# A change to a kernel

A Trainium2 kernel in raw Bass. Each change is traced through the code before it is run; then its result is given, and at the end why.

## The inputs

The reference program's inputs, by name, type and shape:

~~~text
x: float32 [8, 1024, 64]
adj: float32 [1024, 1024]
L0_gnn_H: float32 [1024, 64]
L0_gnn_W: float32 [64, 64]
L0_gnn_W_ind: float32 [64, 64]
L0_gnn_a_node: float32 [64]
L0_gnn_a_gn: float32 [64]
L0_gnn_a_ge: float32 [64]
L0_gnn_fcW: float32 [64, 128]
L0_gnn_fcb: float32 [128]
L0_gnn_av: float32 [128]
L1_gnn_node_embeddings: float32 [1024, 16]
L1_gnn_Wq: float32 [64, 64]
L1_gnn_bq: float32 [64]
L1_gnn_Wk: float32 [64, 64]
L1_gnn_bk: float32 [64]
L1_gnn_Wv: float32 [64, 64]
L2_gnn_embedding: float32 [1024, 16]
L2_gnn_weight: float32 [16, 3, 64, 64]
L2_gnn_bias: float32 [16, 64]
L3_gnn_net_params: float32 [8192]
~~~

## The kernel

This version passes the check below. Parts that the changes do not touch are left out, as marked.

~~~python
from contextlib import ExitStack
import concourse.bass as bass
from concourse import mybir
F32 = mybir.dt.float32
F32R = mybir.dt.float32r
BF16 = mybir.dt.bfloat16
I32 = mybir.dt.int32
ALU = mybir.AluOpType
ACT = mybir.ActivationFunctionType
AX = mybir.AxisListType
P = 128
B = 8
N = 1024
F = 64
E = 64
NT = N // P
BP = B // 2
BF = B * F
HALF = N // 2
# ... lines 20 to 42 left out
W_EARLY = W_A16 + F * BP
W_FC = W_EARLY
W_FCB = W_FC + 2 * P
W_AV = W_FCB + 1
W_GE = W_AV + 1
# ... lines 48 to 54 stand in the diff
    ctx = ExitStack()
    with ctx:
        def sb(name, shape, dt=F32):
            return ctx.enter_context(nc.sbuf_tensor(name, shape, dt))
        stage_sems = []
        def sem(name):
            stage_sems.append(nc.alloc_semaphore(name))
            return stage_sems[-1]
# ... lines 63 to 66 left out
        PS = ctx.enter_context(nc.psum_tensor("PS", [P, 8, 512], F32))
# ... lines 68 to 70 left out
        WT = sb("WT", [P, WW])
        SLOT = NT * BF
        SLOTS_IN_ARENA = 7
        arena_at = -(-nc.sbuf_base // 32) * 32
        arena = sb("arena", [P, SLOTS_IN_ARENA * SLOT])
        def rounded(name, column, shape):
            n = 1
            for k in shape[1:]:
                n *= k
            assert column + n <= SLOTS_IN_ARENA * SLOT
            return nc.alloc_sbuf_tensor_at(name, shape, F32R, offset=arena_at + 4 * column)
        def node_major(slot):
            return arena[:, slot * SLOT:(slot + 1) * SLOT].rearrange("p (t c) -> p t c", t=NT)
        def feature_major(slot):
            return arena[:, slot * SLOT:(slot + 1) * SLOT].rearrange("p (q n) -> p q n", q=BP)
        ident = CN[:, C_ID:C_ID + P]
        ones = CN[:, C_ONE:C_ONE + P]
        def bits(ap):
            return ap.bitcast(F32)
        def wt(at, n, rows=P):
            return WT[0:rows, at:at + n]
        def tile(t):
            return slice(t * P, (t + 1) * P)
# ... lines 94 to 113 left out
        def norm_scales(dve, n, at=0, sign=0.5):
            g = slice(at, at + n)
            even, odd = LN_ST[:, g, 1], LN_ST[:, g, 4]
            a, b, v, m = (t[:, g] for t in (LN_A, LN_B, LN_V, LN_M))
            dve.tensor_tensor(m, even, odd, ALU.add)
            dve.tensor_tensor(v, LN_ST[:, g, 2], LN_ST[:, g, 5], ALU.add)
            link(dve, dve.tensor_tensor(a, even, odd, ALU.subtract))
            link(dve, dve.scalar_tensor_tensor(b, a, 16.0, a, ALU.mult, ALU.mult))
            dve.tensor_scalar(m, m, sign, None, ALU.mult)
            link(dve, dve.tensor_tensor(v, v, b, ALU.add))
            dve.tensor_scalar(v, v, 1.0 / F, EPS, ALU.mult, ALU.add).then_inc(ln_var, 1)
# ... lines 125 to 131 left out
        def norm_apply(engine, x, n_at, tiles, graphs, centre=ALU.subtract):
# ... lines 133 to 153 left out
        XWH = rounded("XWH", 5 * SLOT, [P, NT, BF])
        XWL = rounded("XWL", 6 * SLOT, [P, NT, BF])
        IND = node_major(3)
        RAW = arena[:, 3 * SLOT:4 * SLOT].rearrange("p (r n) -> p r n", n=N)
        EX = feature_major(1)
        ET = arena[:, 6 * SLOT:7 * SLOT].rearrange("p (t q c) -> p t q c", t=NT, q=BP)
        ROWS = 2 * B
        SC = arena[0:F, 5 * SLOT:5 * SLOT + N]
        LK = arena[0:F, 5 * SLOT + N:5 * SLOT + 2 * N]
        maskT = arena[64:128, 4 * SLOT:4 * SLOT + N]
        TERMS = rounded("TERMS", 4 * SLOT + N, [P, N])
        PICK = rounded("PICK", 5 * SLOT + 2 * N, [P, BF])
        WS = arena[:, 5 * SLOT + 2 * N + BF:5 * SLOT + 2 * N + BF + BP * F].rearrange("p (q c) -> p q c", c=F)
        eff = arena[:, 4 * SLOT + 2 * N:4 * SLOT + 2 * N + NT * E]
        P1 = arena[:, 4 * SLOT + 2 * N + NT * E:4 * SLOT + 3 * N].rearrange("p (t e) -> p t e", e=E)
        LOT, HIT = (arena[:, 4 * SLOT + 3 * N + i * NT * (ROUNDS + 1):4 * SLOT + 3 * N + (i + 1) * NT * (ROUNDS + 1)]
                    for i in range(2))
        hN = arena[:, 4 * SLOT + 3 * N:4 * SLOT + 3 * N + NT * E].rearrange("p (t e) -> p t e", e=E)
        limN = arena[:, 4 * SLOT + 3 * N + NT * E:5 * SLOT].rearrange("p (t e) -> p t e", e=E)
# ... lines 173 to 200 left out
        spare = sb("spare", [P, 2 * N + BF])
# ... lines 202 to 204 left out
        consts_in, early_in, weights_in, x_in, hT_in, hN_in, one_ready = (
            sem(s) for s in ("consts_in", "early_in", "weights_in", "x_in", "hT_in", "hN_in", "one_ready"))
        xT_in = [sem(f"xT_in{q}") for q in range(BP)]
        adj_in = [sem(f"adj_in{i}") for i in range(4)]
        adjh_ready, adjl_ready, rest_seen, rest_ready, xwh_ready = (
            sem(s) for s in ("adjh_ready", "adjl_ready", "rest_seen", "rest_ready", "xwh_ready"))
        h_ready, h_out, xw_ready, xw_out = sem("h_ready"), sem("h_out"), sem("xw_ready"), sem("xw_out")
        pick_ready, mask_ready, ws_ready, ws_out = sem("pick_ready"), sem("mask_ready"), sem("ws_ready"), sem("ws_out")
        sc_ready, sc_out, lk_out, high_out, low_out, lg_in, ex_max, ex_done = (
            sem(s) for s in ("sc_ready", "sc_out", "lk_out", "high_out", "low_out", "lg_in", "ex_max", "ex_done"))
        hg_ready, hg_out = sem("hg_ready"), sem("hg_out")
        ind_ready, deg_ready, diag_ready, rdg_ready, ind_out = (
            sem(s) for s in ("ind_ready", "deg_ready", "diag_ready", "rdg_ready", "ind_out"))
        et_ready, et_outA, et_outD = sem("et_ready"), sem("et_outA"), sem("et_outD")
        rz_ready, agg_ready, agg_out, aex_done, he_ready = (
            sem(s) for s in ("rz_ready", "agg_ready", "agg_out", "aex_done", "he_ready"))
        heT_ready, heT_out, fce_ready, the_done, se_ready, sm_ready, seB_ready, seB_out = (
            sem(s) for s in ("heT_ready", "heT_out", "fce_ready", "the_done", "se_ready", "sm_ready", "seB_ready", "seB_out"))
        zero_set, dstep, degT_ready, kq_ready, first_ready, sl, agbd_ready, hm_ready = (
            sem(s) for s in ("zero_set", "dstep", "degT_ready", "kq_ready", "first_ready", "sl", "agbd_ready", "hm_ready"))
# ... lines 225 to 249 left out
        fold_ready, agh_ready, agl_ready, agn_ready, hph_ready, hpl_ready = (
            sem(s) for s in ("fold_ready", "agh_ready", "agl_ready", "agn_ready", "hph_ready", "hpl_ready"))
        ns_half, ns_ready, r_ready, nt_ready, nst_out, est_ready, sT_ready, self_ready, nsg_ready, selg_ready, small_ready = (
            sem(s) for s in ("ns_half", "ns_ready", "r_ready", "nt_ready", "nst_out", "est_ready", "sT_ready", "self_ready",
                             "nsg_ready", "selg_ready", "small_ready"))
        ts_ready, lg_ready, thh_ready, xc_ready, be_ready, cc_ready, gath_ready, m_ready, z_ready, e_ready, t_ready, w_ready = (
            sem(s) for s in ("ts_ready", "lg_ready", "thh_ready", "xc_ready", "be_ready", "cc_ready", "gath_ready", "m_ready",
                             "z_ready", "e_ready", "t_ready", "w_ready"))
        acc_done, acc_out, rn_ready, g_done = (sem(s) for s in ("acc_done", "acc_out", "rn_ready", "g_done"))
# ... lines 259 to 278 left out
        with nc.Block() as block:
            @block.sync
            def _(sp):
                for q in range(BP):
                    sp.dma_start(XT[:, q, :], x_tr[q * P:(q + 1) * P, :]).then_inc(xT_in[q], 16)
                sp.dma_start(hN, h_nat.rearrange("(t p) e -> p t e", p=P)).then_inc(hN_in, 16)
                for t in range(NT):
                    if t >= 4:
                        sp.wait_ge(adjl_ready, t - 3)
                    sp.dma_start(RAW[:, t % 4, :], adj_tr[t * P:(t + 1) * P, :]).then_inc(adj_in[t % 4], 16)
                sp.wait_ge(ind_ready, NT)
                sp.dma_start(XN.rearrange("p t (b f) -> p t b f", f=F),
                             x_nat.rearrange("(t p) b f -> p t b f", p=P)).then_inc(x_in, 16)
                sp.wait_ge(x_in, 16)
            @block.gpsimd
            def _(pool):
# ... lines 295 to 300 left out
                for t in range(NT):
                    pool.wait_ge(adj_in[t % 4], 16 * (t // 4 + 1))
                    pool.wait_ge(adjh_ready, t + 1)
                    pool.tensor_tensor(ADJL[:, t, :], RAW[:, t % 4, :], bits(ADJH[:, t, :]), ALU.subtract).then_inc(adjl_ready, 1)
                def low(t):
                    pool.wait_ge(hph_ready, t + 1)
                    pool.tensor_tensor(HPL[:, t, :], HP[:, t, :], bits(HPH[:, t, :]), ALU.subtract).then_inc(hpl_ready, 1)
# ... lines 308 to 331 left out
            def _(act):
                act.dma_start(WT[:, 0:W_EARLY], weights[:, 0:W_EARLY]).then_inc(early_in, 16)
                act.dma_start(maskT, h_tr).then_inc(hT_in, 16)
                act.dma_start(CN[:, :], consts).then_inc(consts_in, 16)
                act.dma_start(WT[:, W_EARLY:WW], weights[:, W_EARLY:WW]).then_inc(weights_in, 16)
# ... lines 337 to 339 left out
                def h_copy(t):
                    act.wait_ge(h_ready, t + 1)
                    act.activation(HP[:, t, :], PS[:, 2 + t % 2, :], ACT.Copy, bias=1.0).then_inc(h_out, 1)
# ... lines 343 to 346 left out
                def turned_copy(q):
                    act.wait_ge(et_ready, TURNS.index(q) + 1)
# ... lines 349 to 353 left out
                def scores_copy(half):
                    act.wait_ge(sc_ready, half + 1)
                    act.activation(SC[:, half * HALF:(half + 1) * HALF], PS[0:F, half, :], ACT.Copy).then_inc(sc_out, 1)
# ... lines 357 to 404 left out
                act.activation(AEX[:, :, :], AG[:, :, :], ACT.Exp, bias=CN[:, C_M1:C_M1 + 1]).then_inc(aex_done, 1)
# ... lines 406 to 414 left out
                for par in range(2):
                    act.activation(THE[:, par:BP:2, :], PS[:, 6 + par, 2 * P:4 * P].rearrange("p (a c) -> p a c", c=P), ACT.Tanh,
                                   bias=wt(W_FCB, 1)).then_inc(the_done, 1)
# ... lines 418 to 429 left out
                def sigmoid():
                    act.activation(BE[:, :, :], TH[:, :, :], ACT.Copy, scale=0.5, bias=0.5).then_inc(be_ready, 1)
# ... lines 432 to 439 left out
                act.activation(AGM1[:, :], bits(AGS[:, :]), ACT.Copy, scale=-1.0).then_inc(agn_ready, 1)
# ... lines 441 to 455 left out
                for t in range(NT):
                    with act.Fori(first[t], first[t + 1]) as j:
                        def grow(c):
                            act.wait_ge(z_ready, CHUNKS * j + (c + 1))
                            act.activation(S1[:, c, :], S0[:, c, :], ACT.Exp, bias=CN[:, C_M1:C_M1 + 1]).then_inc(e_ready, 1)
# ... lines 461 to 485 left out
            def _(dve):
# ... lines 487 to 494 left out
                def xw_low(t):
                    dve.wait_ge(xwh_ready, t + 1)
                    dve.tensor_tensor(XWL[:, t, :], PS[:, xw_bank(t), :], bits(XWH[:, t, :]), ALU.subtract).then_inc(xw_out, 1)
# ... lines 498 to 501 left out
                def turned_copy(q):
                    dve.wait_ge(et_ready, TURNS.index(q) + 1)
# ... lines 504 to 517 left out
                for half in range(2):
                    s = slice(half * HALF, (half + 1) * HALF)
                    dve.wait_ge(high_out, half + 1)
                    dve.tensor_tensor(TERMS[32:48, s], LK[32:48, s], bits(TERMS[32:48, s]), ALU.subtract).then_inc(low_out, 1)
# ... lines 522 to 583 left out
                dve.scalar_tensor_tensor(degE[:, :], none[:, :], float(E), degH[:, :], ALU.mult, ALU.add).then_inc(degT_ready, 1)
# ... lines 585 to 587 left out
                dve.tensor_reduce(rdg[:, :], DIAG, AX.X, ALU.add).then_inc(diag_ready, 1)
# ... lines 589 to 601 left out
                dve.tensor_reduce(kq[:, :], kst[:, :], AX.X, ALU.add).then_inc(kq_ready, 1)
# ... lines 603 to 622 left out
                for t in range(NT):
# ... lines 624 to 626 left out
                    if t == 2:
                        dve.wait_ge(agh_ready, 1)
                        dve.tensor_tensor(AGS[64:128, :], PS[64:128, 7, :], bits(AGS[64:128, :]), ALU.subtract).then_inc(agl_ready, 1)
# ... lines 630 to 637 left out
                for t in range(NT):
                    with dve.Fori(first[t], first[t + 1]) as j:
# ... lines 640 to 645 left out
                        def shift(c, nth):
                            dve.wait_ge(m_ready, CHUNKS * j + nth)
                            dve.tensor_tensor(S0[:, c, :], S0[:, c, :], PS[:, 2 + bank_of[c], :], ALU.add).then_inc(z_ready, 1)
# ... lines 649 to 682 left out
            def _(pe):
                def h_part(t, q):
                    return pe.matmul(PS[:, 2 + t % 2, tile(q)], XT[:, q, tile(t)], wt(W_H, P), start=True, stop=True)
                def node_scores():
                    pe.wait_ge(early_in, 16)
                    pe.matmul(PS[:, 7, 0:BP * F], wt(W_HT, P), wt(W_A16, BP * F), start=True, stop=True).then_inc(ws_ready, 1)
# ... lines 689 to 800 left out
                for q in range(BP):
                    ins = pe.matmul(PS[:, 6 + q % 2, 2 * P + q // 2 * P:3 * P + q // 2 * P], wt(W_FC + (q % 2) * P, P), HET[:, q // 2, :], start=True, stop=True)
# ... lines 803 to 807 left out
                for q in range(BP):
                    ins = pe.matmul(PS[:, 5, q:q + 1], THE[:, q, :], wt(W_AV, 1), start=True, stop=True)
# ... lines 810 to 828 left out
                def small_sums(t):
                    for c in range(CHUNKS):
                        acc = PS[:, 5, SMALL_AT + 17 * c:SMALL_AT + 17 * c + 17]
                        pe.matmul(acc, bits(SELF[:, c, :]), SM[:, :], start=True, stop=False, skip_group_check=True)
# ... lines 833 to 902 left out
        TNH = arena[:, 2 * SLOT:3 * SLOT].rearrange("p (s w b n) -> p s w b n", s=2, w=2, n=HALF)
        KP = sb("KP", [P, BP, NT, 2])
        ft_ready, ft_out, fc_ready, tn_done, th_diff, av_done, kap_ready, kap_scaled, ig_ready, ig_scaled, gx_last = (
            sem(s) for s in ("ft_ready", "ft_out", "fc_ready", "tn_done", "th_diff", "av_done", "kap_ready", "kap_scaled",
                             "ig_ready", "ig_scaled", "gx_last"))
        xr_ready, x1_shift, x1_centredP, x1_centredD, x1_doneP, x1_doneD, x1_doneA = (
            sem(s) for s in ("xr_ready", "x1_shift", "x1_centredP", "x1_centredD", "x1_doneP", "x1_doneD", "x1_doneA"))
# ... lines 910 to 915 left out
        def gate_banks(kind, i):
            at = 2 * (pairs_of_banks.index((kind, i)) % 3)
            return PS[:, at:at + 2, :]
        def x1_norm(engine, q, first, tiles):
            return norm_apply(engine, X1[:, first:first + tiles, tile(q)], 2 * NT * q + 2 * first, tiles, 2, ALU.add)
        BY_POOL, BY_DVE = 4, 2
        BY_ACT = NT - BY_POOL - BY_DVE
        X1T = feature_major(0)
# ... lines 924 to 934 stand in the diff
                  for i in range(3)]
        NMX, ZZ, RZ = SMALLS
# ... lines 937 to 945 stand in the diff
        LAG = 2
# ... lines 947 to 959 stand in the diff
            return PS[:, at:at + 2, :]
        def v_banks(q):
            at = (4, 6, 6, 6)[q]
            return PS[:, at:at + 2, :]
        W01F = arena[:, SLOT:SLOT + D * F]
        W2F = arena[:, SLOT + D * F:SLOT + 2 * D * F]
        EB = arena[0:D, SLOT + 2 * D * F:SLOT + 2 * D * F + N + F]
        BO = sb("BO", [P, NT, F])
        w_in, eb_in, bo_ready, bo_out = (sem(s) for s in ("w_in", "eb_in", "bo_ready", "bo_out"))
# ... lines 969 to 984 stand in the diff
                sp.dma_start(W01F, w01).then_inc(w_in, 16)
            @block.tensor
            def _(pe):
                rest = pe.value_load(has_rest[0:1, 0:1], min_val=0, max_val=1)
                def gate_free(kind, i):
                    at = pairs_of_banks.index((kind, i))
                    if at >= 3:
                        was, j = pairs_of_banks[at - 3]
                        pe.wait_ge(ft_out if was == "turn" else tn_done, j + 1)
# ... lines 994 to 999 left out
                def hidden(u):
# ... lines 1001 to 1003 left out
                    for par in range(2):
                        r = slice(64 * par, 64 * par + 64)
                        ins = pe.matmul(gate_banks("hidden", u)[:, par, :], WT[r, W_FC + par * P:W_FC + (par + 1) * P],
                                        FT[r, 2 * w + q % 2, half * HALF:(half + 1) * HALF], start=True, stop=True)
                    ins.then_inc(fc_ready, 1)
                def score(q, half):
# ... lines 1010 to 1012 left out
                    for t in range(4):
                        for par in range(2):
                            at = 2 * (4 * half + t) + par
                            ins = pe.matmul(PS[:, 6 + q % 2, at:at + 1], TNH[:, (2 * q + half) % 2, 1, par, tile(t)], wt(W_AV, 1),
# ... lines 1017 to 1032 left out
                def values_of(q):
# ... lines 1034 to 1040 left out
                    for t in range(NT):
                        if t == NT // 2 and q == BP - 1:
                            pe.wait_ge(xT1_outD, 1)
                        ins = pe.matmul(v_banks(q)[:, t // 4, (t % 4) * P:(t % 4 + 1) * P], X1T[:, q, tile(t)], wt(W_V, P),
# ... lines 1045 to 1056 left out
                        if half:
                            score(q, 0)
                        elif q >= 1:
                            score(q - 1, 1)
                turn_x1(0)
                score(BP - 1, 1)
# ... lines 1063 to 1088 stand in the diff
                project(0)
                for q in range(2, BP):
                    turn_x1(q)
                    values_of(q)
# ... lines 1093 to 1117 stand in the diff
                    q, m = i // NT, i % NT
                    pe.wait_ge(avn_ready, i + 1)
                    if m == 0:
                        if q >= 1:
                            pe.wait_ge(o_copied, q)
# ... lines 1123 to 1125 left out
                    for half in range(2):
                        c = slice(half * HALF, (half + 1) * HALF)
                        for par in range(2):
                            r = slice(64 * par, 64 * par + 64)
                            ins = pe.matmul(PS[r, 6 + half, :], AVN[:, i % RING, par, :], EF[2 * (i % RING) + par][:, c],
                                            start=(m == 0), stop=(m == NT - 1), skip_group_check=True)
                    ins.then_inc(pv_done, 1)
                def turn_back(q):
                    banks_free("T", q)
                    pe.wait_ge(o_copied, q + 1)
                    back = banks("T", q)
                    for t in range(NT):
                        ins = pe.transpose(back[:, t // 4, (t % 4) * P:(t % 4 + 1) * P], OT[q % 2][:, tile(t)], ident)
                    ins.then_inc(oT_ready, 1)
                for i in range(PAIRS + LAG):
# ... lines 1141 to 1148 stand in the diff
                        turn_back(q - 1)
                turn_back(BP - 1)
                pe.wait_ge(eb_in, 16)
                pe.wait_ge(o_copied, BP)
                for t in range(NT):
# ... lines 1154 to 1156 left out
            def _(act):
                def features_out(i):
# ... lines 1159 to 1161 left out
                    act.activation(FT[:, 2 * (i % 2) + i // 2 % 2, :], gate_banks("turn", i).rearrange("p a n -> p (a n)"), ACT.Copy,
                                   bias=-1.0).then_inc(ft_out, 1)
                def bent(u):
# ... lines 1165 to 1168 left out
                    act.activation(TNH[:, (2 * q + half) % 2, w, :, :], gate_banks("hidden", u), ACT.Tanh,
                                   bias=wt(W_FCB, 1)).then_inc(tn_done, 1)
# ... lines 1171 to 1174 left out
                def x1_apply(q):
                    act.wait_ge(x1_shift, q + 1)
                    for t in range(NT - BY_ACT, NT):
                        for par in range(2):
                            g = 2 * NT * q + 2 * t + par
                            x = X1[:, t, (2 * q + par) * F:(2 * q + par + 1) * F]
                            ins = act.activation(x, x, ACT.Identity, bias=LN_B[:, g:g + 1], scale=LN_Y[:, g:g + 1])
# ... lines 1182 to 1194 left out
                def turned(q):
                    act.wait_ge(xT1_ready, q + 1)
                    if q < BP - 1:
                        act.activation(X1T[:, q, :], turned_banks(q).rearrange("p a n -> p (a n)"), ACT.Copy).then_inc(xT1_outA, 1)
                    else:
                        act.activation(X1T[:, q, 0:HALF], turned_banks(q)[:, 0, :], ACT.Copy).then_inc(xT1_outA, 1)
# ... lines 1201 to 1213 left out
                x1_apply(BP - 2)
                high_values(1)
                turned(2)
                x1_apply(BP - 1)
                high_values(2)
# ... lines 1219 to 1232 stand in the diff
                    act.wait_ge(pv_done, NT * (q + 1))
                    if q >= 2:
                        act.wait_ge(oT_ready, q - 1)
                    act.activation(OT[q % 2], PS[:, 6:8, :].rearrange("p a c -> p (a c)"), ACT.Copy).then_inc(o_copied, 1)
                for i in range(PAIRS):
                    q, m = i // NT, i % NT
                    if m == LAG and q >= 1:
                        sums_out(q - 1)
                    if i >= RING:
                        act.wait_ge(pv_done, i - RING + 1)
                    for par in range(2):
# ... lines 1244 to 1251 stand in the diff
            @block.gpsimd
            def _(pool):
                def difference(q):
                    pool.wait_ge(ft_ready, 2 * q + 2)
                    pool.tensor_tensor(X1[:, :, tile(q)], IND[:, :, tile(q)], GN[:, :, tile(q)], ALU.subtract).then_inc(ig_ready, 1)
                def x1_apply(q):
                    g = slice(2 * NT * q, 2 * NT * (q + 1))
# ... lines 1259 to 1265 left out
                pool.tensor_tensor(XN[:, NT - 1, :], XN[:, NT - 1, :], GN[:, NT - 1, :], ALU.add).then_inc(gx_last, 1)
# ... lines 1267 to 1303 left out
            def _(dve):
                def difference(q, half):
                    s = (2 * q + half) % 2
                    dve.wait_ge(tn_done, 4 * q + 2 * half + 2)
                    dve.tensor_tensor(TNH[:, s, 1, :, :], TNH[:, s, 1, :, :], TNH[:, s, 0, :, :], ALU.subtract).then_inc(th_diff, 1)
                def mixed(q):
                    x = X1[:, :, tile(q)]
                    dve.wait_ge(kap_ready, q + 1)
                    dve.tensor_scalar(KP[:, q, :, :], KP[:, q, :, :], 0.5, 0.5, ALU.mult, ALU.add).then_inc(kap_scaled, 1)
# ... lines 1313 to 1318 left out
                    dve.tensor_tensor(x, x, XN[:, :, tile(q)], ALU.add).then_inc(xr_ready, 1)
# ... lines 1320 to 1343 left out
                def low_values(q):
                    for part in range(1 if q < BP - 1 else 2):
# ... lines 1346 to 1349 left out
                        dve.tensor_tensor(y, v.rearrange("p a (t c) -> p (a t) c", c=P), bits(x), ALU.subtract).then_inc(v_out, 1)
                low_values(0)
                low_values(1)
                normalise(BP - 1)
                low_values(2)
                dve.wait_ge(xT1_ready, BP + 1)
# ... lines 1356 to 1367 stand in the diff
                    dve.wait_ge(oT_ready, q + 1)
                    dve.scalar_tensor_tensor(X1[:, :, tile(q)], banks("T", q).rearrange("p a (t c) -> p (a t) c", c=P), 0.0,
                                             X1[:, :, tile(q)], ALU.max, ALU.add).then_inc(o_out, 1)
                def statistics(q, part):
                    dve.wait_ge(o_out, q + 1)
                    first = 2 * NT * q
                    norm_stats(dve, lambda i: X1[:, (i - first) // 2, (2 * q + i % 2) * F:(2 * q + i % 2 + 1) * F],
                               range(first + 4 * part, first + 4 * part + 4))
                def norm_pair(q):
                    norm_scales(dve, 2 * NT, 2 * NT * q)
# ... lines 1378 to 1395 stand in the diff
                        if m == 0:
                            statistics(q - 2, 3)
                        if m == 1:
                            norm_pair(q - 2)
                norm_pair(BP - 2)
                residual(BP - 1)
# ... lines 1402 to 1412 left out
        XX = spare[:, 0:N].rearrange("p (b k f) -> p b k f", b=B, f=F)
        ZH = rounded("ZH", 5 * SLOT, [P, NT, BF])
        ZL = rounded("ZL", 6 * SLOT, [P, NT, BF])
        AH = rounded("AH", 0, [P, NT, BF])
        AL = rounded("AL", SLOT, [P, NT, BF])
        GH = rounded("GH", 5 * SLOT, [P, BP, N])
        GL = rounded("GL", 6 * SLOT, [P, BP, N])
        WH = rounded("WH", 2 * SLOT, [P, 2, D * F])
        WL = rounded("WL", 2 * SLOT + 2 * D * F, [P, 2, D * F])
        KH = rounded("KH", 0, [P, 2, B, P])
        KL = rounded("KL", 2 * B * P, [P, 2, B, P])
        NH = rounded("NH", 4 * SLOT, [P, NT, BF])
        NL = rounded("NL", SLOT, [P, NT, BF])
        w_diff, wh_ready, wl_ready, x3_init = (sem(s) for s in ("w_diff", "wh_ready", "wl_ready", "x3_init"))
        z_h, z_l, a1_ready, a1_out, a_h, a_l, a2_ready, g_h, g_l = (
            sem(s) for s in ("z_h", "z_l", "a1_ready", "a1_out", "a_h", "a_l", "a2_ready", "g_h", "g_l"))
        kT_ready, k_raw, k_h, k_l, y_ready, acc_step, sy_ready, yp_step, x3_sum = (
            sem(s) for s in ("kT_ready", "k_raw", "k_h", "k_l", "y_ready", "acc_step", "sy_ready", "yp_step", "x3_sum"))
        shift_ready, x3_done, n_h, n_l = (sem(s) for s in ("shift_ready", "x3_done", "n_h", "n_l"))
        xx_ready = sem("xx_ready")
# ... lines 1433 to 1437 left out
        SY = spare[:, N:2 * N].rearrange("p (i c) -> p i c", i=SYS)
        YP = [AGBD[:, :, :].rearrange("p b f -> p (b f)"), spare[:, 2 * N:2 * N + BF]]
# ... lines 1440 to 1443 left out
        def four_banks(t, j):
            at = 4 * (j % 2)
            return slice(at, at + 4)
        turn_banks = slice(2, 4)
        RAWK = XX[:, :, :, :].rearrange("p b k f -> p b (k f)")
        def four(g):
            return slice(g * 4 * F, (g + 1) * 4 * F)
# ... lines 1451 to 1457 left out
        lt_ready, lt_out, z_r, z1_h, z1_l, z2_out, x4_centredP, x4_centredD, x4_doneP, x4_doneD, stored = (
            sem(s) for s in ("lt_ready", "lt_out", "z_r", "z1_h", "z1_l", "z2_out", "x4_centredP", "x4_centredD",
# ... lines 1460 to 1466 left out
        def two_banks(kind, u):
            at = 2 * (layers.index((kind, u)) % 4)
# ... lines 1469 to 1471 left out
        def x4_norm(engine, q, half):
            return norm_apply(engine, X4[:, 4 * half:4 * half + 4, tile(q)], 2 * NT * q + 8 * half, 4, 2, ALU.add)
        x4_doneA, x4_shift = sem("x4_doneA"), sem("x4_shift")
        with nc.Block() as block:
            @block.sync
            def _(sp):
                def normalised(q):
                    if q == 0:
                        sp.wait_ge(x4_doneP, 1)
                        sp.wait_ge(x4_doneD, 1)
                    if q == 1:
                        sp.wait_ge(x4_doneP, 2)
                        sp.wait_ge(x4_doneA, NT)
                    if q == 2:
                        sp.wait_ge(x4_doneA, 3 * NT)
                    if q == 3:
                        sp.wait_ge(x4_doneP, 3)
                        sp.wait_ge(x4_doneD, 2)
                for b in range(B):
                    if b % 2 == 0:
                        normalised(b // 2)
                    sp.dma_start(out[b].rearrange("(t p) f -> p t f", p=P), X4[:, :, b * F:(b + 1) * F]).then_inc(stored, 16)
                sp.wait_ge(stored, 16 * B)
            @block.gpsimd
            def _(pool):
                pool.wait_ge(w_in, 32)
                pool.tensor_tensor(W01F[0:F, :], W01F[0:F, :], W2F[0:F, :], ALU.subtract).then_inc(w_diff, 1)
# ... lines 1499 to 1502 left out
                for k, w in ((0, W01F), (1, W2F)):
                    pool.tensor_tensor(WL[:, k, :], w, bits(WH[:, k, :]), ALU.subtract).then_inc(wl_ready, 1)
                def init(t):
                    pool.wait_ge(xx_ready, 2 * t + 2)
                    pool.tensor_tensor(groups(X3[:, t, :]), groups(X2[:, t, :]),
                                       BO[:, t:t + 1, :].broadcast_to([P, B, F]), ALU.add).then_inc(x3_init, 1)
                def low_parts(t):
                    pool.wait_ge(k_h, t + 1)
                    pool.tensor_tensor(KL[:, t % 2, :, :], RAWK, bits(KH[:, t % 2, :, :]), ALU.subtract).then_inc(k_l, 1)
# ... lines 1512 to 1524 left out
                def combine(t):
                    pool.wait_ge(acc_step, DV * unit(t + 1, 0))
                    pool.wait_ge(yp_step, yp_steps(2 * DA * 2 * (t + 1) - 1))
                    pool.tensor_tensor(X3[:, t, :], X3[:, t, :], YP[t % 2], ALU.add).then_inc(x3_sum, 1)
# ... lines 1529 to 1560 left out
            def _(act):
# ... lines 1562 to 1586 left out
                def scaled(t, j):
                    u = unit(t, j)
                    act.wait_ge(acc_step, DV * (u + 1))
                    for d in range(DV, DH):
# ... lines 1591 to 1594 left out
                        act.activation(groups(SY[:, n % SYS, :]), PS[:, four_banks(t, j), d * F:(d + 1) * F], ACT.Copy,
                                       scale=WT[:, e:e + 1]).then_inc(sy_ready, 1)
                def apply_norm(i, k, n):
                    act.wait_ge(shift_ready, i + 1)
                    for g in range(B * NORMS[i][0] + k, B * NORMS[i][0] + k + n):
                        x = X3[:, g // B, (g % B) * F:(g % B + 1) * F]
                        act.activation(x, x, ACT.Identity, bias=LN_B[:, g:g + 1], scale=LN_Y[:, g:g + 1]).then_inc(x3_done, 1)
# ... lines 1602 to 1632 left out
                def x4_apply(q, first, n):
                    act.wait_ge(x4_shift, q)
                    for i in range(first, first + n):
                        g = 2 * NT * q + i
                        x = X4[:, i // 2, (2 * q + i % 2) * F:(2 * q + i % 2 + 1) * F]
                        act.activation(x, x, ACT.Identity, bias=LN_B[:, g:g + 1], scale=LN_Y[:, g:g + 1]).then_inc(x4_doneA, 1)
# ... lines 1639 to 1647 left out
            def _(dve):
                for t in range(NT):
                    dve.wait_ge(z_h, t + 1)
                    dve.tensor_tensor(ZL[:, t, :], X2[:, t, :], bits(ZH[:, t, :]), ALU.subtract).then_inc(z_l, 1)
                dve.wait_ge(wl_ready, 2)
                for t in range(NT):
                    dve.wait_ge(a_h, t + 1)
                    dve.tensor_tensor(AL[:, t, :], XA[:, t, :], bits(AH[:, t, :]), ALU.subtract).then_inc(a_l, 1)
                for i in range(2 * BP):
                    dve.wait_ge(g_h, i + 1)
                    c = slice((i % 2) * HALF, (i % 2 + 1) * HALF)
                    dve.scalar_tensor_tensor(GL[:, i // 2, c], PS[:, 4 + i % 2, :], 2.0, bits(GH[:, i // 2, c]),
                                             ALU.mult, ALU.subtract).then_inc(g_l, 1)
                def accumulate(t, j):
# ... lines 1662 to 1666 left out
                    for d in range(DV):
# ... lines 1668 to 1670 left out
                        dve.scalar_tensor_tensor(acc, PS[:, four_banks(t, j), d * F:(d + 1) * F], WT[:, e:e + 1], acc,
                                                 ALU.mult, ALU.add).then_inc(acc_step, 1)
# ... lines 1673 to 1678 left out
                def next_low(t):
                    dve.wait_ge(n_h, t + 1)
                    dve.tensor_tensor(NL[:, t, :], X3[:, t, :], bits(NH[:, t, :]), ALU.subtract).then_inc(n_l, 1)
# ... lines 1682 to 1699 left out
                for u in range(BP):
                    dve.wait_ge(z1_h, u + 1)
                    dve.scalar_tensor_tensor(NL[:, :, tile(u)], product(u), 0.0, bits(NH[:, :, tile(u)]),
                                             ALU.max, ALU.subtract).then_inc(z1_l, 1)
# ... lines 1704 to 1709 left out
                for q in range(BP):
                    for half in range(2):
                        c = slice(4 * half, 4 * half + 4)
                        dve.wait_ge(z_r, 2 * (BP + q) + half + 1)
                        dve.scalar_tensor_tensor(X4[:, c, tile(q)], product(BP + q)[:, c, :], 0.0, X3[:, c, tile(q)],
                                                 ALU.max, ALU.add).then_inc(z2_out, 1)
# ... lines 1716 to 1724 left out
            def _(pe):
# ... lines 1726 to 1749 left out
                def banks_free(u):
                    if u >= 2:
                        pe.wait_ge(sy_ready, DA * (u - 1))
# ... lines 1753 to 1772 left out
                def third_term(t, j, first):
                    g, dh = j // 2, j % 2
                    c = slice(dh * DH * F, (dh + 1) * DH * F)
                    if t == 0 and j < 2:
                        pe.wait_ge(g_l, 2 * BP if j else 3)
                    for p in range(2):
                        for n, (x, w) in enumerate(((GH, WH), (GH, WL), (GL, WH))):
                            for par in range(2):
                                rows = slice(F * par, F * par + F)
# ... lines 1782 to 1784 left out
                def products(t, j):
                    banks_free(unit(t, j))
# ... lines 1787 to 1798 left out
                def spread_nodes(u, nodes, halves=range(2)):
# ... lines 1800 to 1802 left out
                    for half in halves:
                        c = slice(half * HALF, (half + 1) * HALF)
# ... lines 1805 to 1820 left out
                def features(u):
                    layer, q = u // BP, u % BP
                    for half in range(2):
                        pe.wait_ge(lt_out, 2 * u + half + 1)
                        for t in range(4 * half, 4 * half + 4):
                            ins = pe.matmul(two_banks("features", u)[:, half, (t % 4) * P:(t % 4 + 1) * P], LT[:, u % 4, tile(t)],
                                            wt(W_L3 + layer * P, P), start=True, stop=True)
                        ins.then_inc(z_r, 1)
                def two_banks_free(kind, u):
                    at = layers.index((kind, u))
                    if at < 4:
                        return
                    was, v = layers[at - 4]
                    if was == "spread":
# ... lines 1835 to 1845 left out
                for kind, u in layers[EARLY:-3]:
                    two_banks_free(kind, u)
                    if kind == "features":
# ... lines 1849 to 1861 left out
def kernel(**inputs):
    import numpy as np
    import concourse.bacc as bacc
    from concourse.bass_utils import run_bass_kernel_spmd
    a = {k: np.asarray(v) for k, v in inputs.items()}
    consts = np.zeros((P, CW), np.float32)
    consts[:, C_ID:C_ID + P] = np.eye(P)
    consts[:, C_ID2:C_ID2 + P] = np.tile(np.eye(F), (2, 2))
    consts[:, C_ONE:C_ONE + P] = 1
    consts[:, C_BEFORE:C_BEFORE + P] = np.triu(np.ones((P, P)), 1)
    consts[0:NT, C_TRI:C_TRI + NT + 1] = np.triu(np.ones((NT, NT + 1)), 1)
    consts[:, C_STEP:C_STEP + ROUNDS + 1] = ROUND * np.arange(ROUNDS + 1)
    consts[:, C_IOTA:C_IOTA + ROUND] = np.arange(ROUND)
    consts[:, C_PJ:C_M1] = np.arange(1, ROUND * (ROUNDS + 1) + 1).reshape(CHUNKS * (ROUNDS + 1), P).T
    consts[:, C_M1] = -1
    consts[:, C_NEGH:C_NEGH + 2 * NT] = -0.5
    weights = np.zeros((P, WW), np.float32)
    def diagonal(at, w):
        n = w.shape[1]
        weights[0:64, at:at + n] = w
        weights[64:128, at + n:at + 2 * n] = w
    def twice(at, w):
        weights[0:64, at:at + w.shape[1]] = w
        weights[64:128, at:at + w.shape[1]] = w
    diagonal(W_H, a["L0_gnn_W"])
    diagonal(W_IND, a["L0_gnn_W_ind"])
    diagonal(W_HT, a["L0_gnn_W"].T)
    for q in range(BP):
        for at in (W_A16 + F * q, W_A16 + F * q + 32):
            diagonal(at + 2 * q, a["L0_gnn_a_node"][:, None])
            diagonal(at + B + 2 * q, a["L0_gnn_a_gn"][:, None])
    weights[0:64, W_FC:W_FC + P] = a["L0_gnn_fcW"]
    weights[64:128, W_FC + P:W_FC + 2 * P] = a["L0_gnn_fcW"]
# ... lines 1895 to 1905 stand in the diff
    diagonal(W_L3 + P, l3[1])
    w = a["L2_gnn_weight"].transpose(1, 2, 0, 3).reshape(3, F, D * F)
    arrays = {
        "in_x_nat": np.ascontiguousarray(a["x"].transpose(1, 0, 2)),
        "in_x_tr": np.ascontiguousarray(a["x"].transpose(0, 2, 1)).reshape(B * F, N),
        "in_adj_tr": np.ascontiguousarray(a["adj"].T),
        "in_h_nat": np.ascontiguousarray(a["L0_gnn_H"]),
        "in_h_tr": np.ascontiguousarray(a["L0_gnn_H"].T),
        "in_consts": consts,
        "in_weights": weights,
        "in_w01": np.ascontiguousarray(w[0:2].reshape(2 * F, D * F)),
        "in_w2": np.ascontiguousarray(np.concatenate([w[2], w[2]])),
        "in_emb_bias": np.ascontiguousarray(np.concatenate([a["L2_gnn_embedding"].T, a["L2_gnn_bias"]], 1)),
    }
    nc = bacc.Bacc("TRN2", target_bir_lowering=False, num_devices=1)
    args = [nc.dram_tensor(n, v.shape, mybir.dt.from_np(v.dtype), kind="ExternalInput").ap() for n, v in arrays.items()]
    out = nc.dram_tensor("out_0", (B, N, F), F32, kind="ExternalOutput").ap()
# ... lines 1923 to 1925 left out
~~~

## The check

Each version is built for the chip and then run in the instruction-level simulator with its race detector on. The run must end, and the outputs must be finite and agree with the reference within bounds. A version can fail by a data race, a semaphore race, a deadlock, NaN or inf, wrong values, a read of memory that it has not written, or a refusal by the build. The simulator fills memory that was never written with NaN and refuses most reads of bytes that still belong to an earlier tile. The race detector takes semaphore waits and drains, with what follows from them, as order. Queue order serves between TensorE's matmuls and transposes, except in the row-tile case below; on another engine it does not order a compute instruction's write after an earlier compute instruction's read, whatever the distance. It also counts as data races, when nothing orders them, two engines on one PSUM bank and 32-partition quadrant, reads included; two matmuls from different row tiles of one tiling mode into one bank and quadrant; and two Pool instructions in which different Q7 cores both read or both write the same 16 partitions, the cores being counted from each operand's start partition. A wait on an engine's compute instruction covers its earlier compute instructions. Most reads of SBUF or PSUM bytes last written under another tensor's name are refused, padding included.

## Change 1, to the kernel above

~~~diff
--- before.py
+++ after.py
@@ -48,7 +48,7 @@
 W_KQ = W_GE + F
 W_V = W_KQ + P
 W_BKQ = W_V + P
-W_EMB = W_BKQ + 2
+W_EMB = W_BKQ + 1
 W_L3 = W_EMB + NT * D
 WW = W_L3 + 2 * P
 def program(nc, x_nat, x_tr, adj_tr, h_nat, h_tr, consts, weights, w01, w2, emb_bias, out):
@@ -924,11 +924,12 @@
         VH = rounded("VH", 5 * SLOT, [P, NT, BF])
         VL = rounded("VL", 6 * SLOT, [P, NT, BF])
         AV = node_major(1)
-        KST = [[rounded(f"KST{i}{par}", at * SLOT + par * N, [P, N]) for par in range(2)] for i, at in enumerate((4, 0))]
-        QMV = [[rounded(f"QMV{i}{par}", at * SLOT + (2 * (1 - i) + par) * N, [P, N]) for par in range(2)] for i, at in enumerate((4, 2))]
-        KLO = [rounded(f"KLO{i}", 2 * SLOT + (2 + i) * N, [P, N]) for i in range(2)]
+        def column(slot, j):
+            return arena[:, slot * SLOT + j * N:slot * SLOT + (j + 1) * N]
+        KQ = [[column(4, 0), column(4, 1)], [column(4, 3), spare[:, 0:N]], [column(0, 0), column(0, 1)], [column(0, 2), column(2, 3)]]
+        MOVED = [column(4, 2), spare[:, N:2 * N], column(2, 2), column(0, 3)]
         RING = 3
-        EF = [arena[:, 5 * SLOT + j * N:5 * SLOT + (j + 1) * N] for j in range(4)] + [spare[:, j * N:(j + 1) * N] for j in range(2)]
+        EF = [column(5, j) for j in range(4)] + [column(2, j) for j in range(2)]
         OT = [arena[:, 6 * SLOT + i * N:6 * SLOT + (i + 1) * N] for i in range(2)]
         PAIRS = BP * NT
         SMALLS = [arena[:, 6 * SLOT + 2 * N + i * 2 * PAIRS:6 * SLOT + 2 * N + (i + 1) * 2 * PAIRS].rearrange("p (i a) -> p i a", a=2)
@@ -937,9 +938,10 @@
         AVN = arena[:, 6 * SLOT + 3 * N:6 * SLOT + 3 * N + RING * 2 * F].rearrange("p (r a f) -> p r a f", a=2, f=F)
         xT1_ready, xT1_outA, xT1_outD, v_ready, v_h, v_out, av1_ready, av1_outA, av1_outD = (
             sem(s) for s in ("xT1_ready", "xT1_outA", "xT1_outD", "v_ready", "v_h", "v_out", "av1_ready", "av1_outA", "av1_outD"))
-        kqb_ready, kqh_out, kql_out, s1_ready, max_ready, p_ready = (
-            sem(s) for s in ("kqb_ready", "kqh_out", "kql_out", "s1_ready", "max_ready", "p_ready"))
-        klo_moved, qhi_moved, khi_moved = ([sem(f"{s}{i}") for i in range(2)] for s in ("klo_moved", "qhi_moved", "khi_moved"))
+        k_ready, k_out, q_ready, q_out, s1_ready, max_ready, p_ready = (
+            sem(s) for s in ("k_ready", "k_out", "q_ready", "q_out", "s1_ready", "max_ready", "p_ready"))
+        q_moved = [sem(f"q_moved{i}") for i in range(2)]
+        k_moved = [sem(f"k_moved{i}") for i in range(2)]
         rz1_ready, avn_ready, pv_done, o_copied, oT_ready, o_out, centred, centredD, x2_done, x2_doneD = (
             sem(s) for s in ("rz1_ready", "avn_ready", "pv_done", "o_copied", "oT_ready", "o_out",
                              "centred", "centredD", "x2_done", "x2_doneD"))
@@ -947,13 +949,11 @@
         fills = []
         for i in range(PAIRS):
             fills += [("S", 2 * i), ("S", 2 * i + 1)]
-            if i % NT == 2 and i // NT + 1 < BP:
-                fills += [("KQ", 2 * (i // NT + 1)), ("KQ", 2 * (i // NT + 1) + 1)]
             if i % NT == 3 and i // NT >= 1:
                 fills.append(("T", i // NT - 1))
         fills.append(("T", BP - 1))
         def banks(kind, i):
-            at = 2 * i if kind == "KQ" and i < 2 else 2 * (fills.index((kind, i)) % 3)
+            at = 2 * (fills.index((kind, i)) % 3)
             return PS[:, at:at + 2, :]
         def turned_banks(q):
             at = (0, 2, 4, 4)[q]
@@ -969,16 +969,11 @@
         with nc.Block() as block:
             @block.sync
             def _(sp):
-                own = (slice(0, 64), slice(64, 128))
-                for b in range(2 * BP):
-                    i, par = b // 2 % 2, b % 2
-                    mine, other = own[par], own[1 - par]
-                    sp.wait_ge(kql_out, b + 1)
-                    sp.dma_start(bits(KLO[i][mine, :]), bits(QMV[i][par][mine, :])).then_inc(klo_moved[par], 16)
-                    sp.wait_ge(klo_moved[par], 16 * (b // 2 + 1))
-                    sp.dma_start(bits(QMV[i][par][mine, :]), bits(KST[i][par][other, :])).then_inc(qhi_moved[par], 16)
-                    sp.wait_ge(qhi_moved[par], 16 * (b // 2 + 1))
-                    sp.dma_start(bits(KST[i][par][other, :]), bits(KST[i][par][mine, :])).then_inc(khi_moved[par], 16)
+                for q in range(BP):
+                    sp.wait_ge(k_out, q + 1)
+                    sp.dma_start(MOVED[q][0:64, :], KQ[q][0][64:128, :]).then_inc(q_moved[q % 2], 16)
+                    sp.wait_ge(q_out, q + 1)
+                    sp.dma_start(MOVED[q][64:128, :], KQ[q][1][0:64, :]).then_inc(k_moved[q % 2], 16)
                 sp.wait_ge(avn_ready, PAIRS)
                 sp.dma_start(EB, emb_bias).then_inc(eb_in, 16)
                 sp.dma_start(W2F, w2).then_inc(w_in, 16)
@@ -1063,26 +1058,26 @@
                 def banks_free(kind, i):
                     at = fills.index((kind, i))
                     if at < 2:
-                        pe.wait_ge(kql_out, at + 1)
+                        pe.wait_ge(q_out if at else k_out, BP)
                     elif at == 2:
                         pe.wait_ge(av1_outA, 4)
                         pe.wait_ge(av1_outD, 4)
                     else:
                         was, j = fills[at - 3]
-                        pe.wait_ge({"KQ": kql_out, "S": p_ready, "T": o_out}[was], j + 1)
+                        pe.wait_ge({"S": p_ready, "T": o_out}[was], j + 1)
                 def project(q):
                     if q == 0:
                         pe.wait_ge(xT1_outA, 2)
                     else:
-                        banks_free("KQ", 2 * q)
-                        banks_free("KQ", 2 * q + 1)
+                        pe.wait_ge(k_out, q)
+                        pe.wait_ge(q_out, q)
                     for half in range(2):
-                        for par in range(2):
+                        for par, (kind, ready) in enumerate((("K", k_ready), ("Q", q_ready))):
                             r = slice(64 * par, 64 * par + 64)
-                            ins = pe.matmul(banks("KQ", 2 * q + par)[:, half, :], WT[r, W_KQ:W_KQ + P],
-                                            X1T[r, q, half * HALF:(half + 1) * HALF], start=True, stop=True)
+                            ins = pe.matmul(PS[:, 2 * par + half, :], WT[r, W_KQ:W_KQ + P], X1T[r, q, half * HALF:(half + 1) * HALF],
+                                            start=True, stop=True)
                             if half == 1:
-                                ins.then_inc(kqb_ready, 1)
+                                ins.then_inc(ready, 1)
                 turn_x1(1)
                 values_of(0)
                 values_of(1)
@@ -1093,25 +1088,27 @@
                 for t in range(NT):
                     if t >= 2:
                         pe.wait_ge(av1_outD if t % 2 else av1_outA, t // 2)
+                        if t % 2 == 0:
+                            project(t // 2)
                     adjacent(pe, rest, t, PS[:, 4 + t % 2, :], lambda m: VH[:, m, :], lambda m: VL[:, m, :],
                              None if t else (v_h, v_out, lambda m: BP + m // (NT // 2))).then_inc(av1_ready, 1)
                 def scores(i):
                     q, m = i // NT, i % NT
                     if m == 0:
-                        for par in range(2):
-                            pe.wait_ge(khi_moved[par], 16 * (q + 1))
-                    for par in range(2):
-                        banks_free("S", 2 * i + par)
-                        for half in range(2):
-                            c = slice(half * HALF, (half + 1) * HALF)
-                            pe.matmul(banks("S", 2 * i + par)[:, half, :], KST[q % 2][par][:, tile(m)], QMV[q % 2][par][:, c],
-                                      start=True, stop=False)
+                        pe.wait_ge(k_out, q + 1)
+                        pe.wait_ge(q_out, q + 1)
+                        pe.wait_ge(q_moved[q % 2], 16 * (q // 2 + 1))
+                        pe.wait_ge(k_moved[q % 2], 16 * (q // 2 + 1))
+                    keys = (KQ[q][0], MOVED[q])
+                    queries = (MOVED[q], KQ[q][1])
                     for half in range(2):
                         c = slice(half * HALF, (half + 1) * HALF)
                         for par in range(2):
+                            if half == 0:
+                                banks_free("S", 2 * i + par)
                             r = slice(64 * par, 64 * par + 64)
-                            ins = pe.matmul(banks("S", 2 * i + par)[:, half, :], KLO[q % 2][r, tile(m)], QMV[q % 2][par][r, c],
-                                            start=False, stop=True)
+                            ins = pe.matmul(banks("S", 2 * i + par)[:, half, :], keys[par][r, tile(m)], queries[par][r, c],
+                                            start=True, stop=True)
                             if half == 1:
                                 ins.then_inc(s1_ready, 1)
                 def values(i):
@@ -1141,8 +1138,6 @@
                     q, m = i // NT, i % NT
                     if i < PAIRS:
                         scores(i)
-                        if m == 2 and q + 1 < BP:
-                            project(q + 1)
                     if i >= LAG:
                         values(i - LAG)
                     if i < PAIRS and m == 3 and q >= 1:
@@ -1219,14 +1214,11 @@
                 turned(3)
                 high_values(3)
                 def projected(q):
-                    for b in (2 * q, 2 * q + 1):
-                        act.wait_ge(kqb_ready, b + 1)
-                        if q >= 2:
-                            act.wait_ge(s1_ready, 2 * NT * (q - 1))
-                        act.activation(KST[q % 2][b % 2][:, :], banks("KQ", b).rearrange("p a c -> p (a c)"), ACT.Identity,
-                                       bias=wt(W_BKQ + b % 2, 1)).then_inc(kqh_out, 1)
-                projected(0)
+                    act.wait_ge(k_ready, q + 1)
+                    act.activation(KQ[q][0], PS[:, 0:2, :].rearrange("p a c -> p (a c)"), ACT.Identity,
+                                   bias=wt(W_BKQ, 1)).then_inc(k_out, 1)
                 for t in range(0, NT, 2):
+                    projected(t // 2)
                     act.wait_ge(av1_ready, t + 1)
                     act.activation(AV[:, t, :], PS[:, 4, :], ACT.Copy).then_inc(av1_outA, 1)
                 def sums_out(q):
@@ -1244,8 +1236,6 @@
                         act.wait_ge(max_ready, 2 * i + par + 1)
                         act.activation(EF[2 * (i % RING) + par], banks("S", 2 * i + par).rearrange("p a c -> p (a c)"), ACT.Exp,
                                        bias=NMX[:, i, par:par + 1], accum_out=ZZ[:, i, par:par + 1]).then_inc(p_ready, 1)
-                    if m == 2 and q + 1 < BP:
-                        projected(q + 1)
                 sums_out(BP - 1)
                 act.wait_ge(bo_ready, 1)
                 act.activation(BO[:, :, :], PS[:, 7, :].rearrange("p (t f) -> p t f", f=F), ACT.Copy).then_inc(bo_out, 1)
@@ -1356,12 +1346,11 @@
                 dve.tensor_copy(X1T[:, BP - 1, HALF:N], turned_banks(BP - 1)[:, 1, :]).then_inc(xT1_outD, 1)
                 low_values(3)
                 def projected(q):
-                    for b in (2 * q, 2 * q + 1):
-                        dve.wait_ge(kqh_out, b + 1)
-                        dve.scalar_tensor_tensor(QMV[q % 2][b % 2][:, :], banks("KQ", b).rearrange("p a c -> p (a c)"), wt(W_BKQ + b % 2, 1),
-                                                 bits(KST[q % 2][b % 2][:, :]), ALU.add, ALU.subtract).then_inc(kql_out, 1)
-                projected(0)
+                    dve.wait_ge(q_ready, q + 1)
+                    dve.tensor_scalar(KQ[q][1], PS[:, 2:4, :].rearrange("p a c -> p (a c)"), wt(W_BKQ, 1), None,
+                                      ALU.add).then_inc(q_out, 1)
                 for t in range(1, NT, 2):
+                    projected(t // 2)
                     dve.wait_ge(av1_ready, t + 1)
                     dve.tensor_copy(AV[:, t, :], PS[:, 5, :]).then_inc(av1_outD, 1)
                 def residual(q):
@@ -1378,18 +1367,16 @@
                 for i in range(PAIRS + 1):
                     q, m = i // NT, i % NT
                     if i < PAIRS:
+                        if m == 4 and q >= 1:
+                            residual(q - 1)
                         for par in range(2):
                             dve.wait_ge(s1_ready, 2 * i + par + 1)
                             dve.tensor_reduce(NMX[:, i, par:par + 1], banks("S", 2 * i + par), AX.XY, ALU.max,
                                               negate=True).then_inc(max_ready, 1)
-                        if m == 2 and q + 1 < BP:
-                            projected(q + 1)
                     if i >= 1:
                         dve.wait_ge(p_ready, 2 * i)
                         dve.reciprocal(RZ[:, i - 1, :], ZZ[:, i - 1, :]).then_inc(rz1_ready, 1)
                     if i < PAIRS and q >= 1:
-                        if m == 4:
-                            residual(q - 1)
                         if m >= 5:
                             statistics(q - 1, m - 5)
                     if q >= 2:
@@ -1895,11 +1882,9 @@
     weights[:, W_FCB] = a["L0_gnn_fcb"]
     weights[:, W_AV] = a["L0_gnn_av"]
     weights[:, W_GE:W_GE + F] = a["L0_gnn_a_ge"][None, :]
-    weights[0:F, W_KQ:W_KQ + P] = np.concatenate([a["L1_gnn_Wk"], a["L1_gnn_Wq"]], 1)
-    weights[F:P, W_KQ:W_KQ + P] = np.concatenate([a["L1_gnn_Wq"], a["L1_gnn_Wk"]], 1)
+    twice(W_KQ, np.concatenate([a["L1_gnn_Wk"], a["L1_gnn_Wq"]], 1))
     diagonal(W_V, a["L1_gnn_Wv"])
     weights[:, W_BKQ] = np.concatenate([a["L1_gnn_bk"], a["L1_gnn_bq"]])
-    weights[:, W_BKQ + 1] = np.concatenate([a["L1_gnn_bq"], a["L1_gnn_bk"]])
     weights[:, W_EMB:W_EMB + NT * D] = a["L2_gnn_embedding"].reshape(NT, P, D).transpose(1, 0, 2).reshape(P, NT * D)
     l3 = a["L3_gnn_net_params"].reshape(2, F, F)
     diagonal(W_L3, l3[0])
~~~

### Trace

1. The diff, in order:
- W_BKQ shrinks from 2 columns to 1, so W_EMB, W_L3 and WW move by one.
- KST, QMV and KLO are replaced by KQ and MOVED, float32 columns in slots 4, 0, 2 and in `spare`. EF[4] and EF[5] move from `spare` to slot 2.
- The semaphores kqb, kqh, kql, klo, qhi and khi give way to k_ready, k_out, q_ready, q_out, `q_moved[2]` and `k_moved[2]`.
- "KQ" entries leave `fills`.
- The SP block issues two DMAs per q.
- PE `banks_free` and `project` change. Projects 1..3 move into the av1 loop, and `scores` becomes one matmul per half and par.
- ACT and DVE `projected` move into the av1 loops. `residual` moves ahead of the max at m == 4.
- The host weights for W_KQ become `twice`.

2. Weights. The later offsets are symbolic, and `wt(W_BKQ, 1)` is the only read of `W_BKQ` shown. `twice` puts [Wk|Wq] on both row halves, so each product has k in partitions 0..63 and q in 64..127, for batch 2q (par 0) and batch 2q+1 (par 1). MOVED[0:64] takes q of par 0 and MOVED[64:128] takes k of par 1. `keys = (KQ[q][0], MOVED[q])` and `queries = (MOVED[q], KQ[q][1])`, taken on rows r, pair k and q of the same batch. The bias [bk, bq] matches. The values are right, in full float32.

3. Do the overlays collide? SLOT = 4096 = 4N, so column(0, j) is X1T[:, j, :]. ACT writes KQ[2][0] = column(0,0) after k_ready 3, and DVE writes column(0,1) after q_ready 3. Their PE readers, projects 0 and 1 and values_of, come earlier on PE, and a wait covers earlier instructions. KQ[3][0] = column(0,2) is written after k_ready 4, later than project(2). MOVED[3] = column(0,3): rows 0..63 are written after k_out 4, and the K matmuls reading those rows end at k_ready 4. Rows 64..127 follow q_out 4. This closes on those waits.

4. Slot 2 held TNH, whose PE reads in `score(BP - 1, 1)` precede project(0). MOVED[2] (after k_out 3), column(2,3) (after q_ready 4) and EF[4..5] (after max_ready) all come later. Slot 4 is first written by `projected(0)`, still after `high_values(3)` on ACT. `spare[0:N]` is written after q_ready 2. Its earlier users are in lines left out. Every new reader uses the name `arena` or `spare` under which the bytes were written.

5. PSUM in project: par 0 goes to banks 0,1 from rows 0..63, and par 1 to banks 2,3 from rows 64..127. No bank has two row tiles. av1 uses banks 4,5. In `scores`, the two pars use different bank pairs.

6. Deadlock in the av1 loops? ACT at t=0 meets k_ready 1, gives k_out 1, then waits av1_ready 1. DVE at t=1 gives q_out 1, then waits av1_ready 2. PE at t=2 waits av1_outA 1, k_out 1 and q_out 1, then projects 1. ACT at t=2 takes k_ready 2. DVE at t=3 takes q_ready 2. At t=6 PE needs av1_outA 3, k_out 3 and q_out 3, which ACT at t=4 and DVE at t=5 give; DVE's wait before it is av1_ready 4, given at t=3. DVE's last trip is t=7, `projected(3)`. It runs through.

7. Main loop. fills[0..2] are S0, S1, S2. S0 waits k_out 4, S1 waits q_out 4, and S2 waits av1_outA and av1_outD 4. At i=11, T0 is index 24 and waits S21, p_ready 22, given at i=10. DVE's `residual(0)` at i=12 waits oT_ready 1. PE gives that at i=11 after o_copied 1, which ACT's `sums_out(0)` gives at i=10 from pv_done 8 (PE, i=9). S26 waits o_out 1, issued at i=12 ahead of the max for S24. No cycle.

8. The DMA semaphores. SP runs:
`sp.wait_ge(k_out, q + 1)`, then a DMA `.then_inc(q_moved[q % 2], 16)`; `sp.wait_ge(q_out, q + 1)`, then a DMA on `k_moved[q % 2]`.
So q=0 and q=2 both raise q_moved[0], and q=1 and q=3 both raise q_moved[1]. PE at scores(0) waits `q_moved[0] >= 16`. Can the q=2 DMA be in flight by then?

9. SP issues the q=2 DMA after k_out 3. That needs k_ready 3, from project(2) at t=4 of the av1 loop, whose waits are av1_outA 2, k_out 2 and q_out 2. None is a wait on q_moved or k_moved. The first wait on either stands in `scores(0)`, after the whole av1 loop. SP itself no longer waits for a DMA, where the old code waited on klo_moved and qhi_moved between DMAs.

10. Is there another order? Both DMAs are issued by SP, but the Trainium skill (DMA: Bandwidth & Descriptors) says completion is not FIFO per issuing engine, and that each engine posts its +1 separately. With two DMAs in flight on one semaphore, some increments of the q=2 DMA can fill up the 16 while part of the q=0 DMA has not landed. By S0's wait, k_out 4 has passed, so all four q_moved DMAs may have been issued. The wait for 16 on q_moved[0] can be met by either DMA's increments, and nothing orders the q=2 increments after that wait. The same holds for k_moved[0] and for both index-1 semaphores at scores(8).

11. Does the modulo-2 split save it? It would if project(q+2) followed scores of q, but all four projects now precede scores(0). The q=2 wait for 32 is the sum of both DMAs and is sound. The 16 waits are not. `stored` and `w_in` are different, since they are waited on at their full totals.

12. Weighing. Arithmetic, overlays, banks and progress close. The finding is structural: the unordered pair exists on every schedule, even if the q=0 DMA lands long before in simulated time. A stale MOVED[0] read is the data side of the same fault, but the values would probably be right in the simulator. The forecast is that the race detector reports a semaphore race on q_moved or k_moved. The remaining doubt is over unseen users of `spare` and which label the detector gives.

Verdict before the run: it fails with a semaphore race (chance of passing: 7 in 100).

### Result

The version failed with a semaphore race.

~~~text
SemaphoreRace: PE (I-4126) waits for semaphore $137 q_moved0 >= 16, which can be met by SP (I-3527) (incremented it to 16) and also by SP (I-3535) (incremented it to 32): on hardware the wait may pass after either.
~~~

## Trying a fix

Step 10 found this fault: I-4126 is the `q_moved[0] >= 16` wait in `scores(0)`, I-3527 the q=0 DMA (to 16) and I-3535 the q=2 DMA (to 32). `k_moved` and both index-1 semaphores share the slip; waiting for full totals mends all four.

~~~diff
--- before.py
+++ after.py
@@ -1098,6 +1098,6 @@
                         pe.wait_ge(k_out, q + 1)
                         pe.wait_ge(q_out, q + 1)
-                        pe.wait_ge(q_moved[q % 2], 16 * (q // 2 + 1))
-                        pe.wait_ge(k_moved[q % 2], 16 * (q // 2 + 1))
+                        pe.wait_ge(q_moved[q % 2], 16 * (BP // 2))
+                        pe.wait_ge(k_moved[q % 2], 16 * (BP // 2))
                     keys = (KQ[q][0], MOVED[q])
                     queries = (MOVED[q], KQ[q][1])
~~~

Each semaphore receives two DMAs, 32 in all, and every wait now asks for 32, so no increment is left uncounted. No deadlock arises: the DMAs need only `k_out` and `q_out`, which the av1 loops give before `scores(0)`. No semaphore or memory is added. What remains is a fault that the first one hid, most likely over unseen earlier users of `spare`. Chance of passing: 86 in 100.

The patched version passed the check.

The run confirms that full totals clear the race and bring no deadlock here; the patched version was not run on a chip. The patch cures the fault with more order than needed: `scores(0)` now waits for the q=2 DMAs and `scores(8)` for q=3's, giving up that overlap. "give before `scores(0)`" is false: `k_out` 4 may come after PE reaches it; no DMA waits for `scores(0)`, so progress holds.

## Why change 1 failed

The Trainium skill's DMA page gives the rule: with two DMAs in flight on one semaphore, the later one's early engine increments can fill the count before the earlier has landed. So a chip is exposed to a stale `MOVED[0]`; how often was not run. Before the change, PE's `khi_moved` waits for q preceded `project(q + 1)`, and SP waited out each `klo_moved` and `qhi_moved` DMA.

The trace in hindsight. Steps 8 to 10 decided it, and step 11 rightly separated the sound 32 wait from the 16 waits. The recounts hold: T0 at index 24 waits S21, and S26 waits `o_out` 1.

One sentence of step 10 is false: `k_out` 4 need not have passed when PE waits on `q_moved[0]`, because `scores(0)` makes that wait before `banks_free("S", 0)` waits on `k_out` at BP. PE has by then passed only `k_out` 3, in `project(3)`. That is enough for the q=2 DMA to be issued, so the conclusion stands.

Step 4 left the earlier users of `spare` open, as those lines are left out. The patched version keeps the same overlays, banks and loops and differs from the failing one only in the counts of two waits, so under the checker that doubt and the progress claims of steps 6 and 7 are settled.

To carry over. When producers such as `project` are hoisted ahead of the consumer's first wait, recount how many DMAs can be in flight on each shared semaphore. A wait for less than the full total on a semaphore that several DMAs raise is safe only if each DMA that the wait does not count is ordered after the wait, or after the completion of the DMAs that it counts.
